# A change to a kernel

A Trainium2 kernel in raw Bass. Each change is traced through the code before it is run; then its result is given, and at the end why.

## The inputs

From the reference program:

~~~python
kernel_name = 'mk_hybrid_d1_jaxref_r8_8c02e3'
~~~

The reference program's inputs, by name, type and shape:

~~~text
L0_attn_a_x: float32 [8, 512, 128]
L0_attn_a_W_qkv: float32 [128, 384]
L0_attn_a_W_out: float32 [128, 128]
L0_attn_b_w_qkv: float32 [384, 128]
L0_attn_b_w_ky: float32 [128, 128]
L0_attn_b_w_proj: float32 [128, 128]
L0_ffn_sg_w: float32 [256, 128]
L0_ffn_su_w: float32 [256, 128]
L0_ffn_sd_w: float32 [128, 256]
L0_ffn_router_w: float32 [8, 128]
L0_ffn_routing_bias: float32 [8]
L0_ffn_wg: float32 [8, 256, 128]
L0_ffn_wu: float32 [8, 256, 128]
L0_ffn_wd: float32 [8, 128, 256]
~~~

## The kernel

This version passes the check below. Parts that the changes do not touch are left out, as marked.

~~~python
from contextlib import ExitStack
import numpy as np
import concourse.bass as bass
from concourse import mybir
F32 = mybir.dt.float32
F32R = mybir.dt.float32r
I32 = mybir.dt.int32
ALU = mybir.AluOpType
ACT = mybir.ActivationFunctionType
AX = mybir.AxisListType
B, T, D = 8, 512, 128
H, HD = 16, 8
TT = T // 128
E, INNER = 9, 256
IC = INNER // 128
ROUTED = E - 1
# ... lines 17 to 30 left out
PAGES = pages_of(B)
# ... lines 32 to 54 left out
    tables["before"] = np.tile(np.tril(np.ones((ROUTED, ROUTED)), -1).reshape(1, -1), (128, 1))
# ... lines 56 to 68 left out
def build(nc, x_in, ins, out):
    ctx = ExitStack()
    with ctx:
        def sb(name, shape, dtype=F32):
            return ctx.enter_context(nc.sbuf_tensor(name, shape, dtype))
        def sem(name):
            return ctx.enter_context(nc.semaphore(name))
        psum = ctx.enter_context(nc.psum_tensor("psum", [128, 8, 512], F32))
        def bank(n, width=512):
            return psum[:, n, 0:width]
# ... lines 79 to 81 left out
        ident = const["identity"]
# ... lines 83 to 92 left out
        def signals(engine, prefix, passed=1.0, **steps):
            made = [(sem(f"{prefix}_{name}"), k) for name, k in steps.items()]
# ... lines 95 to 101 left out
        ring_b = sb("ring_b", [128, 12 * T])
# ... lines 103 to 109 left out
        def spare(width, counted=[8 * T]):
            counted[0] += width
            return ring_a[:, counted[0] - width:counted[0]]
        loaded_x = [sem(f"loaded_x{n}") for n in range(4)]
        loaded_first, loaded = sem("loaded_first"), sem("loaded")
        setup, set_zero, set_values = sem("setup"), sem("set_zero"), sem("set_values")
# ... lines 116 to 118 left out
        class Norm:
            def __init__(self, name, used, used_count, used_before=0):
# ... lines 121 to 126 left out
                self.go = sem(f"{name}_go")
# ... lines 128 to 140 left out
            def vector_hat(self, v, n):
                v.wait_ge(self.rstd_ready, n + 1)
                v.wait_ge(self.turned, n)
                for t in range(TT):
                    nc.vector.tensor_scalar(x_hat[:, t, :], xs(n, t), mean_var[:, t, 0:1], rstd[:, t:t + 1],
                                            ALU.subtract, ALU.mult).then_inc(self.hat_ready, 1)
            def tensor_turn(self, pe, n, to):
                pe.wait_ge(self.hat_ready, n * TT + TT)
                pe.wait_ge(self.xT_ready, n)
                for t in range(TT):
                    mm = nc.tensor.transpose(bank(to)[:, t * 128:(t + 1) * 128], x_hat[:, t, :], ident[:])
                mm.then_inc(self.turned, 1)
            def scalar_copy(self, a, n, frm):
                a.wait_ge(self.turned, n + 1)
                a.wait_ge(self.used, n * self.used_count - self.used_before)
                nc.scalar.copy(xT[:], bank(frm)).then_inc(self.xT_ready, 1)
# ... lines 157 to 172 left out
        tiles = lambda ap: ap.rearrange("p (t n) -> p t n", t=TT)
# ... lines 174 to 188 left out
        def a_output(pe, b):
            pe.wait_ge(a_o, b)
            pe.wait_ge(na.xT_ready, min(b, B) + 1)
# ... lines 192 to 201 left out
        def a_project_q(pe, n):
            pe.wait_ge(na.xT_ready, n + 1)
# ... lines 204 to 241 left out
        def a_keep_heads(v, b):
            v.wait_ge(a_sum, b)
            v.wait_ge(a_num, b - 1)
            nc.vector.tensor_tensor(kv_bd[:, 0:D], bank(5, D), const["same_head"][:], ALU.mult).then_inc(a_bd, 1)
            nc.vector.tensor_scalar(kv_bd[:, D:D + H], const["head_mask"][:], psum[:, 5, D:D + 1], None,
                                    ALU.mult).then_inc(a_bd, 1)
        def a_divide(v, b):
# ... lines 249 to 254 left out
            nc.vector.tensor_tensor(o_tok[:].rearrange("p t (h d) -> p t h d", d=HD),
                                    num_den(5)[:, :, 0:D].rearrange("p t (h d) -> p t h d", d=HD),
                                    rec[:].unsqueeze(3).broadcast_to([128, TT, H, HD]),
                                    ALU.mult).then_inc(a_o, 1)
# ... lines 259 to 261 left out
        def a_rotate(v, b, n, prod, first_bank, table):
            v.wait_ge(a_feat, 2 * b + n - 1)
            for m in range(2):
                nc.vector.tensor_tensor(prod[:, m, :], bank(first_bank + m), table[:, m, :], ALU.mult).then_inc(a_prod, 1)
# ... lines 266 to 326 left out
        def a_copy_output(a, b):
            a.wait_ge(a_oT, b)
            a.wait_ge(a_y, b - 1)
            nc.scalar.copy(oT[:], bank(7)).then_inc(a_oTc, 1)
# ... lines 331 to 334 left out
        def a_scalar_step(a, b):
            if b <= B:
                a.wait_ge(a_vm, b + 1)
                a.wait_ge(a_sum, b - 1)
                nc.scalar.copy(v_ones[:, b % 2, :, 0:D], tiles(bank(7))).then_inc(a_v, 1)
# ... lines 340 to 358 left out
        def attn_a_pool(p):
# ... lines 360 to 362 left out
            for b in range(1, B + 1):
# ... lines 364 to 370 left out
                if b in (5, 6):
                    g = b - 5
                    whole, high, low = w["w_expert"][:, g * INNER:(g + 1) * INNER], w_shared[:, g, 0, :], w_shared[:, g, 1, :]
# ... lines 374 to 376 left out
            sends = (0, 5, 8, 11, 14, 2 * ffn_1.tiles(0))
# ... lines 378 to 381 left out
        pause_room, paused, pauses = sb("pause_room", [128, 256]), sem("paused"), [0]
# ... lines 383 to 386 left out
        split_high, split_low, x_zeroed = sem("split_high"), sem("split_low"), sem("x_zeroed")
        x_sorted = nc.dram_tensor("x_sorted", (PAGES * 128, D), F32, kind="Internal").ap()
        x_marked = nc.dram_tensor("x_marked", (PAGES * 128, ROW), F32, kind="Internal").ap()
        y_token = nc.dram_tensor("y_token", (1 + 2 * B * T + 4 * QUADS * 128, D), F32, kind="Internal").ap()
        marked, marks_read = sem("marked"), sem("marks_read")
        z_loaded = [sem(f"z_loaded{k}") for k in range(4)]
        y_scattered = [sem(f"y_scattered{k}") for k in range(2)]
        token_of, mark_read = sb("token_of", [128, QUADS, 4], I32), sb("mark_read", [128, 4])
        y_sorted = nc.dram_tensor("y_sorted", (PAGES * 128, D), F32, kind="Internal").ap()
        w_shared = sb("w_shared", [128, 2, 2, INNER], F32R)
        x_rows = r_rows[:, 0:B * TT * D].rearrange("p (r t n) -> p r t n", r=B, t=TT)
        rows_marked = r_rows[:].rearrange("p (r t n) -> p r t n", r=B, t=TT)
        def marks_of(first, last):
            return r_rows[:].rearrange("p (k n) -> p k n", n=ROW)[:, first:last, D]
        fetched = r_rows[:, 0:B * TT * D].rearrange("p (r a t n) -> p r a t n", r=4, a=2, t=TT)
        slot_rows = ring_a[:, 0:4 * T].rearrange("p (r s n) -> p r s n", r=4, s=4)
# ... lines 403 to 411 stand in the diff
        chosen = sb("chosen", [128, MOST * ROUTED], F32R)
        rows_of = sb("rows_of", [128, 2, B * TT], I32)
        gate = sb("gate", [128, 2, B * TT])
        table = sb("table", [1, 2, PAGES], I32)
        by_expert = lambda ap: ap.rearrange("p (t e) -> p t e", e=ROUTED)
# ... lines 417 to 419 left out
        reached = work_room[0:1, 0:PAGES * ROUTED].rearrange("p (s e) -> p s e", s=PAGES)
# ... lines 421 to 424 left out
        over, ahead, limit, room_left, next_row, next_free, opened = (spare(ROUTED) for _ in range(7))
        page_expert, passed_all = spare(PAGES)[0:1], spare(PAGES)[0:1]
        PRODUCTS = ((0, 0), (0, 1), (1, 0))
        CHOSEN, GATED = 14, 18
        PAGED = {"first": 29, "middle": 25, "last": 25}
        RANKS_READ = {"first": 33, "middle": 36, "last": 28}
        ROWS = {"first": 37, "middle": 32, "last": 32}
        SOON_TABLE = 45
        LINKS = {"first": 49, "middle": 42, "last": 38}
# ... lines 434 to 447 left out
        rows_back = [sem(f"rows_back{k}") for k in range(4)]
        x_loaded = [sem(f"x_loaded{k}") for k in range(4)]
        y_stored = [sem(f"y_stored{k}") for k in range(2)]
        stored = sem("stored")
        class Experts:
            def __init__(self, name, previous, chunks, shared_first, shared_after, adds_after, led=False):
                self.previous, self.led, self.chunks = previous, led, chunks
                self.shared_first, self.shared_after, self.adds_after = shared_first, shared_after, adds_after
                self.following = NothingFollows()
                self.all_pairs, self.all_quads = (PAGES + 1) // 2, (PAGES + 3) // 4
                self.early = B - chunks[-1]
                self.first_late = self.early + 1
                self.quads_soon = (2 * chunks[0] * TT - ROUTED + 1) // 4
                self.first_in_rest = 7 if led else 4
# ... lines 462 to 478 stand in the diff
                self.items, self.down_bank, self.turn_bank_order = self.orders()
            def orders(self):
                items = [("shared", b, c) for b in self.shared_first for c in range(IC)]
                down = [("shared", b) for b in self.shared_first]
                late_turn = lambda n: [("turn", self.batch_turned(n))] if self.first_late <= self.batch_turned(n) <= B else []
                turns = [user for n in range(self.offset) for user in late_turn(n)] + [("quad", 0)]
                for j in range(self.all_pairs):
                    items.append(("pair", j))
                    if j > 1 and j % 2 == 0:
                        down.append(("quad", j // 2 - 1))
                    if j % 2 == 0 and j // 2 + 1 < self.all_quads:
                        turns.append(("quad", j // 2 + 1))
                    for b in self.shared_after.get(j, ()):
                        items += [("shared", b, c) for c in range(IC)]
                        down.append(("shared", b))
                    turns += late_turn(j + self.offset)
                down.append(("quad", self.all_quads - 1))
                return items, down, turns
# ... lines 497 to 500 left out
            def first_of(self, c):
                return 1 + sum(self.chunks[:c])
            def last_of(self, c):
                return sum(self.chunks[:c + 1])
            def chunk_ending(self, b):
                return [c for c in range(len(self.chunks)) if b <= self.last_of(c)][0]
            def tiles(self, c):
                return TT * self.chunks[c]
# ... lines 509 to 512 left out
            def chain_at(self, c, n):
                return sum(LINKS[self.kind(k)] for k in range(c)) + n
# ... lines 515 to 518 left out
            def logit_bank(self, b):
                return psum[:, (1 if self.led else 4) if self.is_early(b) else 7, 0:TT * ROUTED]
            def rank_room(self, c, first, last):
                return psum[:, 7 if c == len(self.chunks) - 1 else 4, (MOST + first) * ROUTED:(MOST + last) * ROUTED]
# ... lines 523 to 535 left out
            def pair_slots(self, j):
                return [i for i in (2 * j, 2 * j + 1) if i < PAGES]
            def quad_slots(self, n):
                return 4 * n, min(4, PAGES - 4 * n)
            def last_pair_item(self, n):
                return self.items.index(("pair", 2 * n + 1))
            def wait_read(self, v, k):
                if k < 0:
                    return
                kind, *which = self.items[k]
# ... lines 546 to 552 stand in the diff
                at = self.down_bank.index(user)
                if at == 0:
                    c = len(self.chunks) - 2
                    pe.wait_ge(self.x_low, self.early)
                    pe.wait_ge(self.chain, self.chain_at(c, RANKS_READ[self.kind(c)]))
                    return
                kind, n = self.down_bank[at - 1]
                if kind == "quad":
                    pe.wait_ge(self.quad_out, n + 1)
                else:
                    pe.wait_ge(self.shared_x, self.shared_count(n))
            def wait_turn_bank(self, pe, user):
                at = self.turn_bank_order.index(user)
# ... lines 566 to 568 left out
                if kind == "quad":
                    pe.wait_ge(self.quad_copied, n + 1)
                else:
                    pe.wait_ge(self.x_low, n)
            def turn(self, pe, b):
                pe.wait_ge(self.hat, TT * b)
# ... lines 575 to 581 left out
                for t in range(TT):
                    mm = nc.tensor.transpose(self.turn_room(b)[:, t * 128:(t + 1) * 128], self.row_tile(b, t), ident[:])
                mm.then_inc(self.turned, 1)
            def tensor_logits(self, pe, b):
                pe.wait_ge(loaded, 16 * len(rest_loads))
                pe.wait_ge(self.xT_ready, b)
# ... lines 588 to 594 left out
                mm.then_inc(self.logits, 1)
            def tensor_ranks(self, pe, c):
                pe.wait_ge(self.chain, self.chain_at(c, CHOSEN))
# ... lines 598 to 605 left out
                mm.then_inc(self.ranks, 1)
            def shared_gate_up(self, pe, b, c):
# ... lines 608 to 610 left out
                if k > 1:
                    pe.wait_ge(self.hidden, k - 1)
                elif k == 0 and self.led:
# ... lines 614 to 616 left out
                    pe.wait_ge(self.chain, self.chain_at(last, RANKS_READ[self.kind(last)]))
# ... lines 618 to 621 left out
                mm.then_inc(self.gate_up, 1)
            def shared_down(self, pe, b):
                k = self.items.index(("shared", b, 0))
                pe.wait_ge(self.hidden, k + IC)
                self.wait_down_bank(pe, ("shared", b))
                for t in range(TT):
                    for c in range(IC):
                        at = 2 * INNER + c * D
                        mm = nc.tensor.matmul(tiles(bank(4))[:, t, :], hidden[:, (k + c) % 8, t * 128:(t + 1) * 128],
                                              w["w_expert"][:, at:at + D], start=c == 0, stop=c == IC - 1)
                mm.then_inc(self.shared_y, 1)
            def loaded_by(self, n):
                return 16 * ((self.quads_earlier + 3 - n % 4) // 4 + n // 4 + 1)
            def quad_turn(self, pe, n):
                pe.wait_ge(x_loaded[n % 4], self.loaded_by(n))
                self.wait_turn_bank(pe, ("quad", n))
                for s in range(self.quad_slots(n)[1]):
                    mm = nc.tensor.transpose(bank(6)[:, s * 128:(s + 1) * 128], self.slot(n, s), ident[:])
                mm.then_inc(self.quad_turned, 1)
            def pair_gate_up(self, pe, j):
                k, n = self.items.index(("pair", j)), j // 2
                slots = self.pair_slots(j)
                soon = n < self.quads_soon
                if j == 0:
                    pe.wait_ge(self.chain, self.chain_at(0, SOON_TABLE))
                if n == self.quads_soon:
                    pe.wait_ge(self.chain, self.chain_at(len(self.chunks) - 1, LINKS["last"]))
                columns = [pe.value_load(table[0:1, 0 if soon else 1, i:i + 1], min_val=3 * INNER, max_val=ROUTED * 3 * INNER)
# ... lines 650 to 680 stand in the diff
            def tensor_shared(self, pe, b):
                self.shared_gate_up(pe, b, 0)
                self.shared_gate_up(pe, b, 1)
                self.shared_down(pe, b)
            def lead_turn(self, pe, k):
                if 1 <= k - 1 <= self.early:
                    self.turn(pe, k - 1)
                if k in (9, 14):
                    self.tensor_ranks(pe, (9, 14).index(k))
# ... lines 690 to 697 left out
            def tensor(self, pe):
                for n in range(self.offset):
                    b, c = self.shared_first[n // IC], n % IC
                    self.shared_gate_up(pe, b, c)
                    if self.led and n == 1:
                        self.previous.finish_tensor(pe)
                    if self.led and n == 2:
                        self.previous.wait_done(pe)
                    if n == self.scored + 1:
                        self.tensor_ranks(pe, len(self.chunks) - 1)
                    if n > 0 and c == 0:
                        self.shared_down(pe, b - 1)
                    self.late_tensor(pe, n)
                self.shared_down(pe, self.shared_first[-1])
                self.quad_turn(pe, 0)
                for j in range(self.all_pairs):
                    self.pair_gate_up(pe, j)
# ... lines 715 to 723 stand in the diff
                        self.tensor_shared(pe, b)
# ... lines 725 to 732 stand in the diff
                        self.following.tensor_step(pe, TENSOR_LEAD[n])
            def scalar_hat(self, a, b):
                a.wait_ge(self.bias_ready, b)
                for t in range(TT):
                    nc.scalar.activation(self.row_tile(b, t), xs(b, t), ACT.Identity, bias=f_nbias[:, t:t + 1],
                                         scale=f_rstd[:, t:t + 1]).then_inc(self.hat, 1)
            def scalar_parts(self, a, b):
                a.wait_ge(self.turned, b)
                a.wait_ge(self.logits, b - 1)
                nc.scalar.copy(self.turned_x(b), self.turn_room(b)).then_inc(self.xT_ready, 1)
                if self.led and b in (5, 6):
                    self.previous.wait_parts_stored(a)
                nc.scalar.copy(self.parts_of(b)[:, 0, :], self.turn_room(b)).then_inc(self.x_high, 1)
            def scalar_exp(self, a, c):
                first, last = self.first_of(c) - 1, self.last_of(c)
                a.wait_ge(self.logit_ready, last)
                if c > 0:
                    a.wait_ge(self.chain, self.chain_at(c - 1, 1))
                nc.scalar.activation(passed_room[:, 0:self.tiles(c) * ROUTED], logit_room[:, first * TT * ROUTED:last * TT * ROUTED],
                                     ACT.Exp, scale=-1.0).then_inc(self.exp_ready, 1)
            def shared_silu(self, a, b, c):
                k = self.items.index(("shared", b, c))
                a.wait_ge(self.gate_up, k + 1)
                if k > 1:
# ... lines 757 to 775 stand in the diff
                if n > 1:
                    a.wait_ge(self.gate_up, self.last_pair_item(n - 2) + 1)
                nc.scalar.copy(x_turned[:, n % 2, 0:width], bank(6, width)).then_inc(self.quad_copied, 1)
            def quad_evict(self, a, n):
                many = self.quad_slots(n)[1]
                a.wait_ge(self.down, 2 * n + 2)
                if n > 1 and self.led:
                    a.wait_ge(y_scattered[n % 2], self.scattered_by(n - 2))
                elif n > 1:
                    a.wait_ge(y_stored[n % 2], 16 * (n // 2))
                nc.scalar.copy(y_out[:, n % 2, 0:many, :], tiles(bank(4))[:, 0:many, :]).then_inc(self.quad_out, 1)
            def quad_store(self, a, n):
                if self.led:
                    return
                first, many = self.quad_slots(n)
                a.wait_ge(self.quad_out, n + 1)
                nc.scalar.dma_start(y_sorted[first * 128:(first + many) * 128, :].rearrange("(s p) d -> p s d", p=128),
                                    y_out[:, n % 2, 0:many, :]).then_inc(y_stored[n % 2], 16)
# ... lines 794 to 796 left out
            def lead_scalar(self, a, k):
# ... lines 798 to 801 left out
                if k in (7, 10):
                    self.scalar_exp(a, (7, 10).index(k))
            def late_scalar(self, a, n):
                if n == self.scored:
                    self.scalar_exp(a, len(self.chunks) - 1)
                if self.first_late + n <= B:
                    self.scalar_hat(a, self.first_late + n)
                if self.first_late <= self.batch_turned(n) <= B:
                    self.scalar_parts(a, self.batch_turned(n))
            def scalar(self, a):
                for n in range(self.offset):
                    self.shared_silu(a, self.shared_first[n // IC], n % IC)
                    self.late_scalar(a, n)
# ... lines 815 to 834 stand in the diff
                for n in range(self.all_pairs - self.lead_from, LEAD_STEPS):
                    if n in SCALAR_LEAD:
                        self.following.scalar_step(a, SCALAR_LEAD[n])
            def pool_rstd(self, p, b):
                p.wait_ge(self.var_ready, b)
                nc.gpsimd.tensor_tensor(f_rstd[:], f_var_eps[:], neg_half[:], ALU.pow).then_inc(self.rstd_ready, 1)
            def send(self, p, c, first=0, last=None):
                if first == 0:
                    p.wait_ge(self.chain, self.chain_at(c, ROWS[self.kind(c)]))
# ... lines 844 to 847 left out
                gt, at = self.tiles(c), self.own(c).start
                for k in range(first, 2 * gt if last is None else min(last, 2 * gt)):
# ... lines 850 to 855 left out
                    nc.gpsimd.indirect_dma_start(
                        out=out, out_offset=bass.IndirectOffsetOnAxis(ap=rows_of[:, n, at + t:at + t + 1], axis=0),
# ... lines 858 to 861 left out
            def mark_second(self, p, c):
                if c == 0:
                    p.wait_ge(self.sent_soon, 16 * self.tiles(0))
                else:
                    p.wait_ge(self.sent, 16 * (sum(2 * self.tiles(k) for k in range(1, c)) + self.tiles(c)))
# ... lines 867 to 870 left out
            def scatter(self, p, n):
                p.wait_ge(self.quad_out, n + 1)
# ... lines 873 to 879 left out
            def load_results(self, sp, b):
# ... lines 881 to 885 left out
                for n in range(2):
                    first = 1 + n * B * T + (b - 1) * T
# ... lines 888 to 896 left out
            def wait_fetch(self, p, b):
                c = self.chunk_ending(b)
                if b == 1:
                    p.wait_ge(self.sent_soon, 16 * 2 * self.tiles(0))
                    p.wait_ge(self.sent, 16 * 2 * (TT * B - self.tiles(0)))
# ... lines 902 to 949 left out
            def sync(self, sp):
                if not self.led:
                    sp.wait_ge(a_feat, 2 * (B + 1))
                for n in range(self.all_quads):
                    first, many = self.quad_slots(n)
                    if n == 0:
                        sp.wait_ge(self.sent_soon, 16 * 2 * self.tiles(0))
                    if n == self.quads_soon:
                        sp.wait_ge(self.sent, 16 * 2 * (TT * B - self.tiles(0)))
                    if n > 3:
                        sp.wait_ge(self.quad_turned, n - 3)
# ... lines 961 to 982 left out
            def vector_stats(self, v, b):
                self.previous.wait_batch(v, b)
# ... lines 985 to 987 left out
                v.wait_ge(self.hat, TT * (b - 1))
# ... lines 989 to 996 left out
            def vector_low(self, v, b):
                v.wait_ge(self.x_high, b)
# ... lines 999 to 1012 left out
            def vector_logits_of(self, v, b):
                v.wait_ge(loaded, 16 * len(rest_loads))
                v.wait_ge(self.logits, b)
# ... lines 1016 to 1019 left out
            def vector_first(self, v, c):
# ... lines 1021 to 1024 left out
                v.wait_ge(self.exp_ready, c + 1)
# ... lines 1026 to 1034 left out
                tt(score, score, rank, ALU.mult).then_inc(self.chain, 1)
# ... lines 1036 to 1038 left out
                tt(first, score, self.spread(c, best[1]), ALU.is_equal).then_inc(self.chain, 1)
                v.wait_ge(self.chain, at + 7)
                nc.vector.scalar_tensor_tensor(left, first, -2.0, prob, ALU.mult, ALU.add).then_inc(self.chain, 1)
            def vector_second(self, v, c):
# ... lines 1043 to 1051 left out
                tt(score, score, rank, ALU.mult).then_inc(self.chain, 1)
# ... lines 1053 to 1057 left out
                tt(by_expert(chosen[:, 0:self.tiles(c) * ROUTED]), first, second, ALU.add).then_inc(self.chain, 1)
            def vector_gates(self, v, c):
# ... lines 1060 to 1066 left out
                tt(gate[:, 0, self.own(c)], best[0], best[5], ALU.mult).then_inc(self.chain, 1)
                tt(gate[:, 1, self.own(c)], best[2], best[5], ALU.mult).then_inc(self.chain, 1)
            def end_of(self, c):
                return pages_end[:, 1 if c == 0 else (c + 1) % 2]
            def vector_pages(self, v, c):
# ... lines 1072 to 1078 left out
                v.wait_ge(self.ranks, c + 1)
# ... lines 1080 to 1088 left out
                if c == 0:
                    stt(over[:], new, -128.0, counts, ALU.mult, ALU.add).then_inc(self.chain, 1)
# ... lines 1091 to 1104 left out
                else:
# ... lines 1106 to 1112 left out
                    stt(ahead[:], opened[:], 128.0, next_free[:], ALU.mult, ALU.subtract).then_inc(self.chain, 1)
            def vector_rows(self, v, c):
                at, gt = self.chain_at(c, PAGED[self.kind(c)]), self.tiles(c)
                tt, ts, stt = nc.vector.tensor_tensor, nc.vector.tensor_scalar, nc.vector.scalar_tensor_tensor
                ranks = by_expert(self.rank_room(c, 0, gt))
# ... lines 1118 to 1121 left out
                if c == 0:
                    ts(limit[:], pages_new[:, 0], 128.0, None, ALU.mult).then_inc(self.chain, 1)
                    at += 1
                    v.wait_ge(self.chain, at)
                    tt(beyond, ranks, self.repeated(c, limit[:]), ALU.is_ge).then_inc(self.chain, 1)
                    v.wait_ge(self.chain, at + 1)
                    stt(beyond, beyond, 128.0, self.repeated(c, ahead[:]), ALU.mult, ALU.mult).then_inc(self.chain, 1)
                    stt(place, self.repeated(c, pages_before[:, 0]), 128.0, ranks, ALU.mult, ALU.add).then_inc(self.chain, 1)
                else:
                    v.wait_ge(self.chain, at)
                    tt(beyond, ranks, self.repeated(c, room_left[:]), ALU.is_ge).then_inc(self.chain, 1)
                    v.wait_ge(self.chain, at + 1)
                    tt(beyond, beyond, self.repeated(c, ahead[:]), ALU.mult).then_inc(self.chain, 1)
                    tt(place, ranks, self.repeated(c, next_row[:]), ALU.add).then_inc(self.chain, 1)
# ... lines 1136 to 1138 left out
                tt(picked, choice, place.unsqueeze(1).broadcast_to([128, 2, gt, ROUTED]), ALU.mult).then_inc(self.chain, 1)
# ... lines 1140 to 1155 left out
            def vector_experts(self, v, c):
# ... lines 1157 to 1159 left out
                if kind == "first":
                    tt(self.end_of(c), opened[:], pages_new[:, 1], ALU.add).then_inc(self.chain, 1)
                    stt(room_left[:], pages_new[:, 1], 128.0, over[:], ALU.mult, ALU.subtract).then_inc(self.chain, 1)
                    stt(next_row[:], opened[:], 128.0, over[:], ALU.mult, ALU.add).then_inc(self.chain, 1)
# ... lines 1164 to 1166 left out
                    stt(passed_all, page_expert, ROUTED - 0.5, page_expert, ALU.is_lt, ALU.mult).then_inc(self.chain, 1)
# ... lines 1168 to 1172 left out
                if kind == "middle":
                    stt(room_left[:], pages_new[:, 0], 128.0, over[:], ALU.mult, ALU.subtract).then_inc(self.chain, 1)
                    stt(ahead[:], pages_new[:, 0], 0.0, ahead[:], ALU.is_gt, ALU.mult).then_inc(self.chain, 1)
# ... lines 1176 to 1182 left out
                stt(page_expert, page_expert, ROUTED - 0.5, page_expert, ALU.is_lt, ALU.mult).then_inc(self.chain, 1)
                v.wait_ge(self.chain, at + 3)
                tt(passed_all, passed_all, page_expert, ALU.add).then_inc(self.chain, 1)
                if kind == "last":
                    self.write_table(v, 1, at + 4)
            def shared_hidden(self, v, b, c):
                k = self.items.index(("shared", b, c))
                v.wait_ge(self.silu, k + 1)
                self.wait_read(v, k - 8)
# ... lines 1192 to 1204 stand in the diff
            def vector_shared(self, v, b):
                self.shared_hidden(v, b, 0)
                self.shared_hidden(v, b, 1)
                self.add_shared(v, b)
            def add_choice(self, v, b, n):
                if n == 0:
# ... lines 1211 to 1217 left out
                for t in range(TT):
                    at = (b - 1) * TT + t
                    ins = nc.vector.scalar_tensor_tensor(xs(b, t), fetched[:, b % 4, n, t, :], gate[:, n, at:at + 1],
                                                         xs(b, t), ALU.mult, ALU.add)
# ... lines 1222 to 1228 left out
            def read_marks(self, v, n):
                many = self.quad_slots(n)[1]
                v.wait_ge(x_loaded[n % 4], self.loaded_by(n))
                marks = slots_marked[:, n % 4, 0:many, D]
                v.wait_ge(marks_read, 2 * n)
                nc.vector.scalar_tensor_tensor(mark_read[:, 0:many], marks, 0.0, const["empty_rows"][:, 4 * n:4 * n + many],
                                               ALU.is_equal, ALU.mult).then_inc(marks_read, 1)
                v.wait_ge(marks_read, 2 * n + 1)
                nc.vector.tensor_tensor(token_of[:, n, 0:many], mark_read[:, 0:many], marks, ALU.add).then_inc(marks_read, 1)
# ... lines 1238 to 1263 left out
            def late_vector(self, v, n):
                last = len(self.chunks) - 1
# ... lines 1266 to 1278 left out
            def vector(self, v):
                late = self.first_late
                for n in range(self.offset):
                    b, c = self.shared_first[n // IC], n % IC
                    if late + n <= B:
                        self.vector_bias(v, late + n)
                    self.shared_hidden(v, b, c)
                    if self.led and n == 0:
                        self.previous.finish_vector(v)
                    if n > 0 and c == 0:
                        self.add_shared(v, b - 1)
# ... lines 1290 to 1295 stand in the diff
                        self.following.vector_step(v, -17)
# ... lines 1297 to 1302 stand in the diff
                        self.vector_shared(v, b)
                    self.late_logits(v, n)
                    self.late_vector(v, n)
                    for b in self.adds_after.get(j, ()):
                        self.add_routed(v, b)
                    if j - self.lead_from in VECTOR_LEAD:
                        self.following.vector_step(v, VECTOR_LEAD[j - self.lead_from])
                for n in range(self.all_pairs - self.lead_from, LEAD_STEPS):
# ... lines 1311 to 1320 left out
        PIECES = ([(0, 0, 0, 0, 512)], [(0, 1, 0, 128, 384), (0, 3, 384, 384, 128)],
# ... lines 1322 to 1325 left out
        ones_s = const["ones_s"][:].rearrange("p (s n) -> p s n", s=GROUPS)
        stack_q, stack_ky, stack_k, stack_qr = (
            stacks[:, k * GROUPS * T:(k + 1) * GROUPS * T].rearrange("p (s n) -> p s n", s=GROUPS) for k in range(4))
        exps = ring_a[:].rearrange("p (r j n) -> p r j n", r=RING, j=4)
        ring = ring_b[:].rearrange("p (r j n) -> p r j n", r=RING, j=4)
# ... lines 1331 to 1337 stand in the diff
        dram_stack = {name: [nc.dram_tensor(f"stack_{name}{k}", (4 * 128, T), F32, kind="Internal").ap() for k in range(3)]
                      for name in KINDS}
        SPLITS = []
        for a in range(-1, B + 1):
            SPLITS += [("qr", a - 1)] if a >= 1 else []
            SPLITS += [(name, a + 1) for name in ("q", "ky", "k")] if a + 1 < B else []
# ... lines 1344 to 1350 left out
        def score_banks():
            last, before = {}, {}
            for n in range(STEPS_A + DUS + LAG):
                m = n - DUS - LAG
                for u in range(2):
                    if n < STEPS_A:
                        pair = u if m < 0 else 0
                        before["A", n, u] = pair, last.get(pair)
                        last[pair] = "A", 2 * n + u + 1
                    if m >= 0:
                        pair = 1
                        before["B", m, u] = pair, last.get(pair)
                        last[pair] = "B", 2 * m + u + 1
            return before
        SCORE_BANKS = score_banks()
        class LogAttention:
            takes_rest = True
            def __init__(self, previous):
                self.previous, self.following = previous, None
                self.all_quads = previous.all_quads
                self.made, self.a_score, self.sums, self.b_score, self.weighted = (
                    sem(f"b_{k}") for k in ("made", "a_score", "sums", "b_score", "weighted"))
                (self.hat, self.xT_ready, self.v_tok, self.high, self.exp, self.ln, self.agg_read, self.r_ready, self.delta_link,
                 self.d_log, self.d_ready) = (sem(f"b_{k}") for k in (
                     "hat", "xT_ready", "v_tok", "high", "exp", "ln", "agg_read", "r_ready", "delta_link", "d_log", "d_ready"))
                (self.stats_done, self.mean_done, self.var_ready, self.bias_ready, self.low, self.clip, self.abs,
                 self.q_ready, self.v_ready, self.corrected, self.emptied, self.o_ready, self.x) = (sem(f"b_{k}") for k in (
                     "stats_done", "mean_done", "var_ready", "bias_ready", "low", "clip", "abs", "q_ready", "v_ready",
                     "corrected", "emptied", "o_ready", "x"))
                self.rstd_ready, self.mask_a, self.mask_b = (sem(f"b_{k}") for k in ("rstd_ready", "mask_a", "mask_b"))
                self.stored = sem("b_stored")
                self.loaded_a = [sem(f"b_loaded_a{k}") for k in range(2)]
                self.loaded_b = [sem(f"b_loaded_b{k}") for k in range(2)]
            def wait_batch(self, eng, b):
                eng.wait_ge(self.x, b)
            def wait_done(self, eng):
                self.wait_batch(eng, B)
            def wait_made(self, eng, name, b):
                eng.wait_ge(self.made, SHARED_BANK.index((name, b)) + 1)
            def wait_shared_bank(self, pe, name, b):
# ... lines 1391 to 1394 left out
                if last == "turn":
                    pe.wait_ge(self.xT_ready, c + 1)
                elif last in ("q", "ky", "k"):
                    pe.wait_ge(self.low, SPLITS.index((last, c)) + 1)
                elif last == "q2":
                    pe.wait_ge(self.q_ready, c + 1)
                elif last == "v":
                    pe.wait_ge(self.v_tok, c + 1)
# ... lines 1403 to 1424 left out
            def score(self, kind, step, u, piece):
                keys, queries, heads = (stack_ky, stack_q, HEADS_A[u]) if kind == "A" else (stack_k, stack_qr, HEADS_B[u])
                pair = SCORE_BANKS[kind, step, u][0]
                s, kb, column, q0, width = piece
# ... lines 1429 to 1477 left out
            def turn(self, pe, b):
                self.wait_shared_bank(pe, "turn", b)
                pe.wait_ge(self.hat, TT * (b + 1))
# ... lines 1481 to 1483 left out
            def project(self, pe, name, b):
                self.wait_shared_bank(pe, name, b)
                pe.wait_ge(self.xT_ready, b + 1)
# ... lines 1487 to 1494 left out
            def sum_prefix(self, pe, b, some):
                if some[0] == 0:
                    self.wait_shared_bank(pe, "prefix", b)
                    pe.wait_ge(self.v_tok, b + 1)
# ... lines 1499 to 1546 left out
            def exponential(self, a, n, u):
# ... lines 1548 to 1550 left out
                first = 2 * SCORE_BANKS["A", n, u][0]
# ... lines 1552 to 1557 left out
            def split_high(self, a, name, b):
# ... lines 1559 to 1565 left out
                nc.scalar.copy(parts[:, u % 2, 0, :], q_scaled[:] if name == "qr" else bank(7)).then_inc(self.high, 1)
            def copy_xT(self, a, b):
                self.wait_made(a, "turn", b)
                nc.scalar.copy(xTs[b % 2], bank(7)).then_inc(self.xT_ready, 1)
            def copy_v(self, a, b):
# ... lines 1571 to 1574 left out
                nc.scalar.copy(v_tok[:, b % 2], tiles(bank(7))).then_inc(self.v_tok, 1)
            def normalise(self, a, b, first):
# ... lines 1577 to 1579 left out
                for t in (first, first + 1):
                    nc.scalar.activation(x_hat[:, t, :], xs(b + 1, t), ACT.Identity, bias=nbias[:, t:t + 1],
                                         scale=rstd[:, t:t + 1]).then_inc(self.hat, 1)
# ... lines 1583 to 1635 left out
            def vector_stats(self, v, b):
                self.previous.wait_batch(v, b + 1)
# ... lines 1638 to 1640 left out
                v.wait_ge(self.hat, TT * b)
# ... lines 1642 to 1653 left out
            def abs_scores(self, v, m, u):
# ... lines 1655 to 1657 left out
                first = 2 * SCORE_BANKS["B", m, u][0]
# ... lines 1659 to 1671 left out
            def copy_values(self, v, b):
                v.wait_ge(self.v_tok, b + 1)
# ... lines 1674 to 1682 left out
            def correct(self, v, b):
# ... lines 1684 to 1686 left out
                nc.vector.tensor_tensor(delta_v, bank(7), delta[:], ALU.mult).then_inc(self.corrected, 1)
                nc.vector.tensor_tensor(delta_n, const["counts"][:], delta[:], ALU.mult).then_inc(self.corrected, 1)
# ... lines 1689 to 1696 left out
            def divide(self, v, b):
                v.wait_ge(self.d_ready, b + 1)
                v.wait_ge(self.emptied, 2 * b + 2)
                nc.vector.tensor_tensor(oT[:], oT[:], d_buf[:], ALU.mult).then_inc(self.o_ready, 1)
# ... lines 1701 to 1743 left out
            def mask(self, p, room, i):
                columns = [column for _, kb, column, q0, _ in PIECES[i] if q0 == kb * 128]
# ... lines 1746 to 1753 left out
            def pool_step(self, p, n):
# ... lines 1755 to 1766 left out
                if n == STEPS_A - DUS:
                    self.previous.wait_batch(p, B)
# ... lines 1769 to 1796 left out
            def sync(self, sp):
                for a in range(-1, B + 1):
# ... lines 1799 to 1801 left out
                    if b >= 0:
                        self.wait_b_read(sp, b, 0)
                        sp.wait_ge(self.stored, 64 * (SPLITS.index(("k", b)) + 1))
                        self.load_stacks(sp, "k", b, 0, self.loaded_b[0])
                        self.store_split(sp, "qr", b)
                        sp.wait_ge(self.stored, 64 * (SPLITS.index(("qr", b)) + 1))
                        self.load_stacks(sp, "qr", b, 0, self.loaded_b[0])
                    if a + 1 < B:
                        self.store_split(sp, "q", a + 1)
                        self.store_split(sp, "ky", a + 1)
                        sp.wait_ge(self.stored, 64 * (SPLITS.index(("ky", a + 1)) + 1))
# ... lines 1813 to 1821 left out
            def wait_done(self, eng):
                self.wait_batch(eng, B)
# ... lines 1824 to 1893 left out
def lay_out(inputs):
    w_qkv = inputs["L0_attn_a_W_qkv"]
    turned = np.arange(D).reshape(H, 2, HD // 2)[:, ::-1].reshape(-1)
# ... lines 1897 to 1899 left out
    up = with_shared(inputs["L0_ffn_su_w"], inputs["L0_ffn_wu"])
    down = with_shared(inputs["L0_ffn_sd_w"], inputs["L0_ffn_wd"])
# ... lines 1902 to 1928 left out
~~~

## The check

Each version is built for the chip and then run in the instruction-level simulator with its race detector on. The run must end, and the outputs must be finite and agree with the reference within bounds. A version can fail by a data race, a semaphore race, a deadlock, NaN or inf, wrong values, a read of memory that it has not written, or a refusal by the build. The simulator fills memory that was never written with NaN and refuses most reads of bytes that still belong to an earlier tile.

## Change 1, to the kernel above

~~~diff
--- before.py
+++ after.py
@@ -403,9 +403,10 @@
         slots_marked = ring_a[:, 0:16 * ROW].rearrange("p (r s n) -> p r s n", r=4, s=4)
         x_turned = ring_a[:, 6 * T:8 * T].rearrange("p (r n) -> p r n", r=2)
         y_out = sb("y_out", [128, 2, 4, 128])
+        v_tok = sb("v_tok", [128, 2, TT, D])
+        w_pages = [ring_b[:, 2 * T:3 * T], ring_b[:, 3 * T:4 * T], *(v_tok[:, k].rearrange("p t n -> p (t n)") for k in range(2))]
         silu_out = ring_b[:, 0:2 * T].rearrange("p (r n) -> p r n", r=2)
         hidden = ring_b[:, 4 * T:12 * T].rearrange("p (r n) -> p r n", r=8)
-        hidden_turned = ring_b[:, 2 * T:4 * T].rearrange("p (r n) -> p r n", r=2)
         parts = sb("parts", [128, 2, 2, T], F32R)
         f_stats, f_mean_var = sb("f_stats", [128, TT, 6]), sb("f_mean_var", [128, TT, 2])
         f_var_eps, f_rstd, f_nbias, nbias = (sb(k, [128, TT]) for k in ("f_var_eps", "f_rstd", "f_nbias", "nbias"))
@@ -462,17 +463,18 @@
                 self.offset = IC * len(shared_first)
                 self.scored = B - self.first_late + 3
                 self.lead_from = self.all_pairs - 9
-                (self.turned, self.logits, self.ranks, self.gate_up, self.quad_turned, self.h_turned, self.down,
+                (self.turned, self.logits, self.ranks, self.gate_up, self.quad_turned, self.down,
                  self.shared_y) = (sem(f"{name}_{k}") for k in (
-                     "turned", "logits", "ranks", "gate_up", "quad_turned", "h_turned", "down", "shared_y"))
-                (self.hat, self.xT_ready, self.x_high, self.exp_ready, self.silu, self.quad_copied, self.h_copied,
+                     "turned", "logits", "ranks", "gate_up", "quad_turned", "down", "shared_y"))
+                (self.hat, self.xT_ready, self.x_high, self.exp_ready, self.silu, self.quad_copied,
                  self.quad_out) = (sem(f"{name}_{k}") for k in (
-                     "hat", "xT_ready", "x_high", "exp_ready", "silu", "quad_copied", "h_copied", "quad_out"))
+                     "hat", "xT_ready", "x_high", "exp_ready", "silu", "quad_copied", "quad_out"))
                 (self.stats_done, self.mean_done, self.var_ready, self.bias_ready, self.x_low, self.logit_ready, self.chain,
                  self.hidden, self.shared_x, self.first_x, self.x) = (sem(f"{name}_{k}") for k in (
                      "stats_done", "mean_done", "var_ready", "bias_ready", "x_low", "logit_ready", "chain", "hidden",
                      "shared_x", "first_x", "x"))
                 self.rstd_ready, self.sent_soon, self.sent = (sem(f"{name}_{k}") for k in ("rstd_ready", "sent_soon", "sent"))
+                self.weights = sem(f"{name}_weights")
                 self.quads_earlier = previous.all_quads if led else 0
                 self.batches_earlier = B if led else 0
                 self.columns = {}
@@ -546,7 +548,7 @@
                 if kind == "shared":
                     v.wait_ge(self.shared_y, self.shared_count(which[0]))
                 else:
-                    v.wait_ge(self.h_turned, which[0] + 1)
+                    v.wait_ge(self.down, which[0] + 1)
             def shared_count(self, b):
                 return 1 + [c for kind, c in self.down_bank if kind == "shared"].index(b)
             def wait_down_bank(self, pe, user):
@@ -650,31 +652,25 @@
                            for i in slots]
                 self.columns[j] = columns
                 pe.wait_ge(self.quad_copied, n + 1)
+                pe.wait_ge(self.weights, self.pages_by(j))
                 if k > 1:
                     pe.wait_ge(self.hidden, k - 1)
-                for m, i in enumerate(slots):
-                    mm = nc.tensor.matmul(bank(2 * (k % 2) + m), x_turned[:, n % 2, (i % 4) * 128:(i % 4 + 1) * 128],
-                                          w["w_expert"][:, bass.ds(columns[m], 2 * INNER)], start=True, stop=True)
+                for g in range(2):
+                    for m, i in enumerate(slots):
+                        for c in range(IC):
+                            at = (m * IC + c) * 128
+                            mm = nc.tensor.matmul(bank(2 * (k % 2) + g)[:, at:at + 128],
+                                                  w_pages[i % 4][:, g * INNER + c * 128:g * INNER + (c + 1) * 128],
+                                                  x_turned[:, n % 2, (i % 4) * 128:(i % 4 + 1) * 128], start=True, stop=True)
                 mm.then_inc(self.gate_up, 1)
-            def pair_turn(self, pe, j):
-                k = self.items.index(("pair", j))
-                if j == 0:
-                    self.previous.wait_done(pe)
-                pe.wait_ge(self.hidden, k + 1)
-                pe.wait_ge(self.h_copied, j)
-                for m in range(len(self.pair_slots(j))):
-                    for c in range(IC):
-                        at = (m * IC + c) * 128
-                        mm = nc.tensor.transpose(bank(5)[:, at:at + 128], hidden[:, k % 8, at:at + 128], ident[:])
-                mm.then_inc(self.h_turned, 1)
             def pair_down(self, pe, j):
-                pe.wait_ge(self.h_copied, j + 1)
+                pe.wait_ge(self.hidden, self.items.index(("pair", j)) + 1)
                 if j % 2 == 0:
                     self.wait_down_bank(pe, ("quad", j // 2))
                 for m, i in enumerate(self.pair_slots(j)):
                     for c in range(IC):
                         at = (m * IC + c) * 128
-                        mm = nc.tensor.matmul(tiles(bank(4))[:, i % 4, :], hidden_turned[:, j % 2, at:at + 128],
+                        mm = nc.tensor.matmul(tiles(bank(4))[:, i % 4, :], hidden[:, self.items.index(("pair", j)) % 8, at:at + 128],
                                               w["w_expert"][:, bass.ds(self.columns[j][m] + (2 * INNER + c * D), D)],
                                               start=c == 0, stop=c == IC - 1)
                 mm.then_inc(self.down, 1)
@@ -715,9 +711,7 @@
                     if j + self.offset == self.scored + 1:
                         self.tensor_ranks(pe, len(self.chunks) - 1)
                     if j > 0:
-                        self.pair_turn(pe, j - 1)
-                    if j > 1:
-                        self.pair_down(pe, j - 2)
+                        self.pair_down(pe, j - 1)
                     if j % 2 == 0 and j // 2 + 1 < self.all_quads:
                         self.quad_turn(pe, j // 2 + 1)
                     for b in self.shared_after.get(j, ()):
@@ -725,8 +719,6 @@
                     self.late_tensor(pe, j + self.offset)
                     if j - self.lead_from in TENSOR_LEAD:
                         self.following.tensor_step(pe, TENSOR_LEAD[j - self.lead_from])
-                self.pair_down(pe, self.all_pairs - 2)
-                self.pair_turn(pe, self.all_pairs - 1)
                 self.pair_down(pe, self.all_pairs - 1)
                 for n in range(self.all_pairs - self.lead_from, LEAD_STEPS):
                     if n in TENSOR_LEAD:
@@ -757,19 +749,11 @@
                     a.wait_ge(self.hidden, k - 1)
                 nc.scalar.activation(silu_out[:, k % 2, :], bank(2 * (k % 2)), ACT.Silu).then_inc(self.silu, 1)
             def pair_silu(self, a, j):
-                k, many = self.items.index(("pair", j)), len(self.pair_slots(j))
+                k, width = self.items.index(("pair", j)), len(self.pair_slots(j)) * INNER
                 a.wait_ge(self.gate_up, k + 1)
                 if k > 1:
                     a.wait_ge(self.hidden, k - 1)
-                first = 2 * (k % 2)
-                nc.scalar.activation(silu_out[:, k % 2, 0:many * INNER].rearrange("p (m n) -> p m n", m=many),
-                                     psum[:, first:first + many, 0:INNER], ACT.Silu).then_inc(self.silu, 1)
-            def pair_copy(self, a, j):
-                width = len(self.pair_slots(j)) * INNER
-                a.wait_ge(self.h_turned, j + 1)
-                if j > 1:
-                    a.wait_ge(self.down, j - 1)
-                nc.scalar.copy(hidden_turned[:, j % 2, 0:width], bank(5, width)).then_inc(self.h_copied, 1)
+                nc.scalar.activation(silu_out[:, k % 2, 0:width], bank(2 * (k % 2), width), ACT.Silu).then_inc(self.silu, 1)
             def quad_copy(self, a, n):
                 width = self.quad_slots(n)[1] * 128
                 a.wait_ge(self.quad_turned, n + 1)
@@ -815,20 +799,17 @@
                 self.quad_copy(a, 0)
                 for j in range(self.all_pairs):
                     self.pair_silu(a, j)
-                    if j > 0:
-                        self.pair_copy(a, j - 1)
                     if j % 2 == 0 and j // 2 + 1 < self.all_quads:
                         self.quad_copy(a, j // 2 + 1)
+                    if j % 2 == 0 and j > 1:
+                        self.quad_evict(a, (j - 2) // 2)
                     if j % 2 == 1 and j > 2:
-                        self.quad_evict(a, (j - 3) // 2)
-                    if j % 2 == 0 and j > 3:
-                        self.quad_store(a, (j - 4) // 2)
+                        self.quad_store(a, (j - 3) // 2)
                     for b in self.shared_after.get(j, ()):
                         self.scalar_shared(a, b)
                     self.late_scalar(a, j + self.offset)
                     if j - self.lead_from in SCALAR_LEAD:
                         self.following.scalar_step(a, SCALAR_LEAD[j - self.lead_from])
-                self.pair_copy(a, self.all_pairs - 1)
                 self.quad_store(a, self.all_quads - 2)
                 self.quad_evict(a, self.all_quads - 1)
                 self.quad_store(a, self.all_quads - 1)
@@ -1192,13 +1173,28 @@
                 nc.vector.tensor_tensor(hidden[:, k % 8, :], bank(2 * (k % 2) + 1), silu_out[:, k % 2, :], ALU.mult
                                         ).then_inc(self.hidden, 1)
             def pair_hidden(self, v, j):
-                k, many = self.items.index(("pair", j)), len(self.pair_slots(j))
+                k, width = self.items.index(("pair", j)), len(self.pair_slots(j)) * INNER
                 v.wait_ge(self.silu, k + 1)
                 self.wait_read(v, k - 8)
-                first = 2 * (k % 2)
-                halves = lambda ap: ap[:, 0:many * INNER].rearrange("p (m n) -> p m n", m=many)
-                nc.vector.tensor_tensor(halves(hidden[:, k % 8, :]), psum[:, first:first + many, INNER:2 * INNER],
-                                        halves(silu_out[:, k % 2, :]), ALU.mult).then_inc(self.hidden, 1)
+                nc.vector.tensor_tensor(hidden[:, k % 8, 0:width], bank(2 * (k % 2) + 1, width), silu_out[:, k % 2, 0:width],
+                                        ALU.mult).then_inc(self.hidden, 1)
+            def pages_by(self, j):
+                return min(2 * j + 2, PAGES)
+            def copy_weights(self, v, j):
+                if j >= self.all_pairs:
+                    return
+                n = j // 2
+                soon = n < self.quads_soon
+                if j == 0:
+                    v.wait_ge(self.chain, self.chain_at(0, SOON_TABLE))
+                if j == 2 * self.quads_soon:
+                    v.wait_ge(self.chain, self.chain_at(len(self.chunks) - 1, LINKS["last"]))
+                if j > 1:
+                    v.wait_ge(self.gate_up, self.items.index(("pair", j - 2)) + 1)
+                for i in self.pair_slots(j):
+                    column = v.value_load(table[0:1, 0 if soon else 1, i:i + 1], min_val=3 * INNER, max_val=ROUTED * 3 * INNER)
+                    nc.vector.tensor_copy(w_pages[i % 4], w["w_expert"][:, bass.ds(column, 2 * INNER)]
+                                          ).then_inc(self.weights, 1)
             def add_shared(self, v, b):
                 v.wait_ge(self.shared_y, self.shared_count(b))
                 nc.vector.tensor_tensor(xs(b, 0, TT), bank(4), xs(b, 0, TT), ALU.add).then_inc(self.shared_x, 1)
@@ -1290,6 +1286,8 @@
                     self.late_logits(v, n)
                     self.late_vector(v, n)
                 self.add_shared(v, self.shared_first[-1])
+                self.copy_weights(v, 0)
+                self.copy_weights(v, 1)
                 for j in range(self.all_pairs):
                     n = j + self.offset
                     if j == self.lead_from:
@@ -1297,6 +1295,7 @@
                     if late + n <= B:
                         self.vector_bias(v, late + n)
                     self.pair_hidden(v, j)
+                    self.copy_weights(v, j + 2)
                     if self.led and j % 2 == 0:
                         self.read_marks(v, j // 2)
                     for b in self.shared_after.get(j, ()):
@@ -1331,7 +1330,6 @@
         xTs = xT[:], o_tok[:].rearrange("p t n -> p (t n)")
         q_scaled = w["w_a"][:, 0:T]
         r_buf, d_buf = x_res[:, B * T:(B + 1) * T], x_res[:, (B + 1) * T:(B + 2) * T]
-        v_tok = sb("v_tok", [128, 2, TT, D])
         delta = sb("delta", [128, T])
         delta_v, delta_n = (y_out[:, k].rearrange("p s n -> p (s n)") for k in range(2))
         KINDS = ("q", "ky", "k", "qr")
~~~

### Trace

**Step 1. The hunks in order.**
- H1: `v_tok` is allocated earlier. `w_pages` becomes four 512-column pages: ring_b[2T:3T], ring_b[3T:4T], v_tok[0], v_tok[1]. `hidden_turned` goes.
- H2: semaphores `h_turned` and `h_copied` go, and `weights` is new.
- H3: `wait_read` for a pair now waits on `down`.
- H4: `pair_gate_up` swaps operands, with gate in bank 2(k%2) and up in the next bank. `pair_turn` goes. `pair_down` reads `hidden`.
- H5, H6: the PE loop issues `pair_down(j - 1)` at trip j. The tail has one `pair_down`.
- H7: `pair_silu` reads one bank. `pair_copy` goes.
- H8: `quad_evict` moves to even j, `quad_store` to odd j. The tail calls stay.
- H9: `pair_hidden` reads one bank. `copy_weights` is new on VectorE.
- H10, H11: `copy_weights(0)` and `(1)` run before the loop, `(j + 2)` inside it.
- H12: the later `v_tok` allocation goes.

**Step 2. Shapes and operands of H4.** The stationary operand is a page slice [128 D, 128 inner] and the moving one is x_turned [128 D, 128 tokens]. The output is [128 inner, 128 tokens] at column (m*2+c)*128. With two pages that fills columns 0..511, one bank; a single page fills 256, matching `width`. Each 128-column matmul starts and stops its own group, so clearing the bank's bits by a later start costs nothing, because bits and not data are cleared (the Trainium skill, PSUM). `pair_down` contracts inner chunk c against columns 2*INNER + c*D. The algebra holds.

**Step 3. Are the pages written before they are read and held until read?** `copy_weights(0)` fills pages 0 and 1, and `copy_weights(1)` fills 2 and 3, so `weights` reaches 4. PE trip 0 needs 2 and trip 1 needs 4. `copy_weights(2)` at vector trip 0 waits for `gate_up` of pair 0 before rewriting pages 0 and 1; with `v.wait_ge(self.gate_up, self.items.index(("pair", j - 2)) + 1)` the reads are over. The last pair needs min(2j+2, PAGES), the exact number of copies.

**Step 4. Removed waits.** `pair_turn` held `previous.wait_done(pe)` at j = 0, guarding bank 5, which the pair path no longer touches. In the led layer the PE still waits at n == 2. The `h_copied` and `h_turned` waits guarded `hidden_turned` and bank 5, both gone. Slot k%8 of `hidden` is now released by `down >= j+1`, which follows the real reader. Whether the following attention writes `v_tok` during the lead is decided by step tables that are left out, so it supports no verdict.

**Step 5. Does the order of users of bank 4 still match `orders()`?** `down` appends ("quad", j//2-1) at even j > 1, then any shared batches of `shared_after[j]`. `orders()` is unchanged. The constructor arguments are left out, so their legal values come from the original loop.
- Original trip j issued `pair_down(j-2)`, then `tensor_shared`. At even j ≥ 2 that call opens quad (j-2)/2. A shared batch there would wait in `wait_down_bank` for `quad_out >= j/2`, which needs `down >= j`, thus `pair_down(j-1)`, issued one trip later on the same PE. That would hang the passing version, so even keys above 0 are excluded.
- At odd j = 3 the original issued `pair_down(1)`, closing quad 0. Scalar then evicted quad 0 in the same trip, before its shared work. Odd keys work.

So keys of the unchanged `shared_after` are odd, or 0.

**Step 6. The same keys under the new loop.** Take a batch b at key 3. The list reads ..., quad 0, shared b, quad 1.
- Trip 1: `pair_down(0)` opens quad 0.
- Trip 2: `pair_down(1)` closes it, and scalar evicts it.
- Trip 3: `pair_down(2)` comes first. Since 2 % 2 == 0 it calls `wait_down_bank(pe, ("quad", 1))`, whose predecessor is shared b, so it executes `pe.wait_ge(self.shared_x, self.shared_count(b))`.
- `shared_x` for b comes from `add_shared`, which waits for `shared_y`, incremented by `shared_down(b)`. The PE issues that in `tensor_shared` later in trip 3.

The PE waits on work behind it in its own stream. Key 1 gives the same: `pair_down(0)` waits for a batch issued after it. Any odd key 2q+1 gives it for quad q. Only key 0 escapes.

**Step 7. Could the table be empty or hold only key 0?** The values are not printed. The PE and vector loops both carry `shared_after` branches inside the pair loop, scalar too, and `orders()` has one, so a nonempty table is strongly suggested but not shown.

**Step 8. Scalar tail of H8.** The original needs all_pairs = P even: its odd-j evictions end at quad (P-4)/2, and the tail adds P/2 - 1. In the new loop, evictions at even j end at (P-4)/2, so each quad is evicted once. Stores at odd j run (j-3)//2, which at j = P-1 is P/2 - 2. The tail then calls `self.quad_store(a, self.all_quads - 2)`, again P/2 - 2. The original loop ended at P/2 - 3, so the tail call was its first store.

In the unled layer the same rows of `y_sorted` are therefore written by two DMAs. No wait in `quad_store` covers the first store: its `quad_out >= n+1` is already met. Two DMAs on one queue are not ordered in their writes (the Trainium skill, DMA bandwidth and descriptors), so that is an unordered pair of DRAM writes, and y_stored gains an extra 16. It comes at the end of the layer.

**Step 9. Other new accesses.** The copies read SBUF and write SBUF in F32 with a register offset, which is legal for VectorE. The table is waited for through SOON_TABLE at pair 0 and the last LINKS at pair 2*quads_soon. In trip j vector runs `copy_weights(j+2)` after `pair_hidden(j)`; its wait on `gate_up` of pair j is already implied, so it adds no cycle.

**Step 10. Weighing.** Two faults stand. The duplicate store is fixed by the printed loops but occurs at the end of the first expert layer. The bank 4 cycle occurs earlier, at the first odd key, and holds on every schedule once such a key exists. The forecast is a deadlock: the PE stops in `pair_down` waiting for `shared_x`. Should the table hold no odd key, the double store would show as a data race.

Verdict before the run: it deadlocks (chance of passing: 6 in 100).

### Result

The version failed with a data race.

~~~text
RaceCondition: Single-core race (core 0)
WRITE(y_sorted) without proper synchronization with prior op WRITE(y_sorted) that updates y_stored0 to 144, but this WRITE only waited on y_stored0 >= 128. Both are SDMA packets (numbered per (queue, engine) ring, over the whole run, in the order their producers registered them): prior is packets on HWDGE queue of Activation (qActDynamicHW) engines 0,1,2,3,4,5,6,7,8,9,10,11,12,13,14,15 (#16 on engine 0); current is packets on HWDGE queue of Activation (qActDynamicHW) engines 0,1,2,3,4,5,6,7,8,9,10,11,12,13,14,15 (#17 on engine 0): same ring (engine 0), but no packet from #16 up to (not includi [cut]
Prior Instruction I-7978 : ACT DMACopy wait:S[f1_quad_out]>=17 out=[dt.float32@y_sorted_set+1048576:[[128, 128], [16384, 4], [1, 128]]] in=[dt.float32@y_out_set:[[1024, 128], [128, 4], [1, 128]]] queue=qActDynamicHW mode=Copy oob_is_err=True cce_op=AluOpType.bypass single_packet=False ant_dge_precooked=True  update:S[y_stored0]+=16
Current Instruction I-7982 : ACT DMACopy wait:S[f1_quad_out]>=17 out=[dt.float32@y_sorted_set+1048576:[[128, 128], [16384, 4], [1, 128]]] in=[dt.float32@y_out_set:[[1024, 128], [128, 4], [1, 128]]] queue=qActDynamicHW mode=Copy oob_is_err=True cce_op=AluOpType.bypass single_packet=False ant_dge_precooked=True  update:S[y_stored0]+=16
~~~

## Trying a fix

Step 8 found this fault. Both instructions wait for `f1_quad_out` at 17, so n is 16, and offset 1048576 is 16 × 512 × 128. `y_stored0` reaching 144 is the ninth even store, quad 16. The repeated tail call must go; the message is cut.

~~~diff
--- before.py
+++ after.py
@@ -811,5 +811,4 @@
                     if j - self.lead_from in SCALAR_LEAD:
                         self.following.scalar_step(a, SCALAR_LEAD[j - self.lead_from])
-                self.quad_store(a, self.all_quads - 2)
                 self.quad_evict(a, self.all_quads - 1)
                 self.quad_store(a, self.all_quads - 1)
~~~

The loop now stores quads 0 to 16 at odd j from 3 to 35, and the tail stores quad 17, so each row block is written once and `y_stored0` ends at 144. The run reached the end of the first expert layer, so no bank 4 cycle stopped it there. The led layer has its own tables: an odd `shared_after` key there would still deadlock, and that remains the chief risk. Chance of passing: 77 in 100.

The patched version passed the check.

The run confirms that deleting the repeated tail call is enough for the check; it was not run on a chip. This cures the fault, adds no wait and keeps the whole change, since the deleted line was an older tail call that the moved stores had made redundant. The led layer passed too, so the deadlock that the forecast feared there did not occur. `quad_store` returns at once in that layer, so it needs no matching edit.

## Why change 1 failed

Within one ring a later DMA's write is not ordered after an earlier DMA's write; a wait for the full completion count orders them, as the Trainium skill's DMA page also says. Before the change `(j - 4) // 2` ended at 15 for j = 34, so the tail call was quad 16's only store.

On a chip both stores carry equal bytes, but their shared semaphore could let a later wait pass early; the later waits are left out, so harm is unclear.

The trace in hindsight. Step 8 had the reported fault with its indices right, and step 10 ranked it below a deadlock whose premise step 7 called "strongly suggested but not shown". The assumption was that `shared_after` holds an odd key because the loops carry a branch for it. A branch over `self.shared_after.get(j, ())` is equally valid with an empty table, and the constructor calls are left out.

The cycle in step 6 follows from its premise. The patched version keeps the same order of `pair_down` and `tensor_shared` and passes, so no odd key is reached, and step 5 had excluded even keys above 0. Key 0 or an empty table remains.

The printed tail and the odd-j store needed no table: with the even pair count of step 8, the unled layer stores quad P/2 - 2 twice on every schedule. That certain fault should have ranked above the conditional one.

To carry over. When a software-pipelined loop has one call moved a trip earlier, recount its last index against the calls left in the tail. Rank a fault fixed by printed bounds above one that depends on an unprinted table.
